# A change to a kernel

A Trainium2 kernel in raw Bass. Each change is traced through the code before it is run; then its result is given, and at the end why.

## The inputs

The reference program's inputs, by name, type and shape:

~~~text
x: float32 [2, 1024, 256]
ctx_1024: float32 [2, 154, 256]
mask_1x1xSxS2_bk1: bool [1, 1, 1024, 154]
L0_xattn_Wq: float32 [256, 1024]
L0_xattn_bq: float32 [1024]
L0_xattn_Wk: float32 [256, 1024]
L0_xattn_bk: float32 [1024]
L0_xattn_Wv: float32 [256, 1024]
L0_xattn_bv: float32 [1024]
L0_xattn_Wo: float32 [1024, 256]
L0_xattn_bo: float32 [256]
L0_ffn_norm_g: float32 [256]
L0_ffn_norm_b: float32 [256]
L0_ffn_slot_g: float32 [256]
L0_ffn_slot_b: float32 [256]
L0_ffn_scale: float32 [1]
L0_ffn_slot_embeds: float32 [16, 64, 256]
L0_ffn_Wg: float32 [16, 256, 512]
L0_ffn_bg: float32 [16, 512]
L0_ffn_Wu: float32 [16, 256, 512]
L0_ffn_bu: float32 [16, 512]
L0_ffn_Wd: float32 [16, 512, 256]
L0_ffn_bd: float32 [16, 256]
~~~

## The kernel

This version passes the check below. Parts that the changes do not touch are left out, as marked.

~~~python
from contextlib import ExitStack
import numpy as np
import concourse.bass as bass
from concourse import mybir
P = 128
F32 = mybir.dt.float32
F32R = mybir.dt.float32r
BF16 = mybir.dt.bfloat16
U8 = mybir.dt.uint8
ALU = mybir.AluOpType
ACT = mybir.ActivationFunctionType
AX = mybir.AxisListType.X
EPS = 1e-5
MASKED = -1e30
PROLOGUE = [("K", 0), ("split", 1), ("zeros",), ("K", 1), ("K", 2), ("K", 3), ("K", 4), ("LN", 0), ("K", 5), ("XN", 0), ("K", 6), ("K", 7), ("split", 2), ("V", 0, 0, 0), ("V", 0, 0, 1), ("xT", 0, 0), ("xT", 0, 1), ("V", 0, 1, 0), ("V", 0, 1, 1), ("mask",), ("Q", 0, 0), ("Q", 0, 1), ("V", 1, 0, 0), ("V", 1, 0, 1), ("V", 1, 1, 0), ("V", 1, 1, 1), ("split", 3)]
LATER_LOGITS_DVE = {"L": 1, "A": 4}
LATER_SLOTS_ACT = {}
LATER_SLOTS_DVE = {}
LATER_SLOTS_POOL = {}
LATER_EXPERTS_ACT = {}
LATER_EXPERTS_DVE = {}
LATER_COMBINE_ACT = {}
LATER_COMBINE_DVE = {}
WARM = 16
LATER_LOGITS = {"E": 4}
SLOTS_HEAD = [("H", 0), ("H", 1), ("D", 0), ("MX", 1, 0), ("MB", 1, 0), ("MX", 1, 1)]
NS, NT, NA = 3, 2, 3
A_LATE = 5
STORE_LAG = 3
LATER_DVE = {"R": 3.5, "T": 0.5}
LATER_ACT = {"S": 2.5, "Q": 0.5}
STEP = "R1 LN S00 PV0 S01 T0 Q0 R0 PV1 Q1 S10 T1 T2 Y0 XN Y1 S11 xT0 xT1"
PASSES = ((0, 0), (1, 0), (0, 1))
def attention_schedule(groups, quads):
    steps = groups * quads
    order = []
    for n in range(steps + 2):
        g, q = divmod(n, quads)
        now, nxt, last, before = n < steps, n + 1 < steps, 1 <= n <= steps, n >= 2
        norm, result = q == 1 and g + 1 < groups, q == 1 and g >= 1
        parts = {"Q0": [("Q", n + 1, 0)] * nxt, "Q1": [("Q", n + 1, 1)] * nxt,
                 "S00": [("S", n, 0, 0)] * now, "S01": [("S", n, 0, 1)] * now,
                 "S10": [("S", n, 1, 0)] * now, "S11": [("S", n, 1, 1)] * now,
                 "R0": [("R", n, 0)] * now, "R1": [("R", n - 1, 1)] * last,
                 "T0": [("T", n - 1, 0)] * last, "T1": [("T", n - 1, 1)] * last, "T2": [("T", n - 1, 2)] * last,
                 "PV0": [("PV", n - 2, 0)] * before, "PV1": [("PV", n - 2, 1)] * before,
                 "LN": [("LN", g + 1)] * norm, "XN": [("XN", g + 1)] * norm,
                 "Y0": [("Y", g - 1, 0)] * result, "Y1": [("Y", g - 1, 1)] * result,
                 "xT0": [("xT", g + 1, 0)] * (q == quads - 2 and g + 1 < groups and now),
                 "xT1": [("xT", g + 1, 1)] * (q == quads - 2 and g + 1 < groups and now)}
        for part in STEP.split():
            order += parts[part]
    return order
def later(order, by):
    at = [i + by.get(ev[0], 0) for i, ev in enumerate(order)]
    return [order[i] for i in sorted(range(len(order)), key=lambda i: (at[i], i))]
def program(nc, io):
    x, ctx, mask = io["x"], io["ctx_1024"], io["mask_1x1xSxS2_bk1"]
    Wq, bq, Wk, bk = (io["L0_xattn_" + n] for n in ("Wq", "bq", "Wk", "bk"))
    Wv, bv, Wo, bo = (io["L0_xattn_" + n] for n in ("Wv", "bv", "Wo", "bo"))
    norm_g, norm_b, slot_g, slot_b = (io["L0_ffn_" + n] for n in ("norm_g", "norm_b", "slot_g", "slot_b"))
    scale, slot_embeds = io["L0_ffn_scale"], io["L0_ffn_slot_embeds"]
    Wg, bg, Wu, bu, Wd, bd = (io["L0_ffn_" + n] for n in ("Wg", "bg", "Wu", "bu", "Wd", "bd"))
    out, logits_dram = io["out"], io["logits"]
    B, N, D = x.shape
    SK = ctx.shape[1]
    DM = Wq.shape[1]
    DH = 64
    E, SLOTS, _ = slot_embeds.shape
    F = Wg.shape[2]
    KD = D // P
    TILES = B * N // P
    TB = N // P
    GROUPS = TILES // 2
    PAIRS = DM // P
    QUADS = PAIRS // 2
    TAIL = SK - P
    PK = 2 * SK
    T4 = 4 * TAIL
    ES = E * SLOTS
    ST = ES // P
    FT = F // P
    DN = D + 2
    assert D == 2 * P and DM == 1024 and ES == 1024 and F == 512 and B == 2 and T4 <= P
    values = [[("V", b, c, 0), ("V", b, c, 1)] for b in range(B) for c in range(2)]
    prologue = [("cT", k) for k in range(KD)] + [("warm", WARM)] + PROLOGUE
    attention = attention_schedule(GROUPS, QUADS)
    last_q, last_y = attention.index(("Q", GROUPS * QUADS - 1, 1)), attention.index(("Y", GROUPS - 1, 0))
    tail = attention[last_q + 1:last_y]
    for t in range(ST):
        at = (t + 1) * len(tail) // ST
        tail.insert(min(at + t, len(tail)), ("seT", t))
    head = attention[:last_q + 1]
    norms = [("SA",)] + [("SB", t) for t in range(ST)]
    for k, ev in enumerate(norms):
        head.insert(head.index(("S", GROUPS // B * QUADS + 1 + k, 0, 0)), ev)
    attention = head + tail + [("N2", 0), ("N2", 1), ("N2", 2), ("x2T", 0)] + attention[last_y:]
    attention_dve = later(attention, LATER_DVE)
    attention_act = later(attention, LATER_ACT)
    logits = []
    for i in range(TILES):
        logits += [("x2T", i + 1)] * (i + 1 < TILES) + [("N2", i + 3)] * (i + 3 < TILES) + [("L", i)]
        logits += [("A", i)] * (i < TILES - A_LATE)
        logits += {TB: [("MX", 0, 0)], TB + 2: [("MB", 0, 0), ("MX", 0, 1)], TB + 4: [("MB", 0, 1)],
                   TB + 5: [("E", 0)], TB + 6: [("E", 1)], TB + 7: [("E", 2)]}.get(i, [])
    logits_act = later(logits, LATER_LOGITS)
    slots = SLOTS_HEAD
    for n in range(B * ST):
        slots += [("H", n + 2)] * (n + 2 < B * ST) + [("E", n + 3)] * (n + 3 < B * ST) + [("D", n + 1)] * (n + 1 < B * ST)
        slots += [("A", TILES - A_LATE + n)] * (n < A_LATE)
        slots += [("MB", 1, 1)] * (n == 0) + [("sT", n)]
    experts = [("GU", 0)]
    for e in range(E):
        experts += [("GU", e + 1)] * (e + 1 < E) + [("HT", e)] + [("EO", e - 1)] * (e >= 1)
    experts.remove(("EO", E - 2))
    experts.remove(("HT", E - 1))
    experts += [("C", 0), ("C", 1), ("HT", E - 1), ("EO", E - 2), ("CT", 0, 0), ("CT", 0, 1), ("EO", E - 1)]
    pieces = [(e, w) for e in range(2) for w in range(3)]
    for kind, e, *_ in experts:
        if e + 2 < E and kind == "GU":
            pieces += [(e + 2, 0), (e + 2, 1)]
        elif e + 2 < E and kind == "EO":
            pieces += [(e + 2, 2)]
    piece_no = {piece: i for i, piece in enumerate(pieces)}
    combine = []
    for i in range(TILES):
        combine += [("CT", i + 1, 0), ("CT", i + 1, 1)] * (i + 1 < TILES) + [("C", i + 2)] * (i + 2 < TILES)
        combine += [("CO", i)]
    acc_no, t_no, s_no, high_no = {}, {}, {}, {}
    for ev in prologue + attention + logits + slots + experts + combine:
        if ev[0] in ("cT", "K", "V", "xT", "Q", "PV", "Y", "seT", "x2T", "MX", "MB", "D", "sT", "HT", "EO", "CO"):
            acc_no[ev] = len(acc_no)
        if ev[0] == "T":
            t_no[ev] = len(t_no)
        if ev[0] == "S":
            s_no[ev] = len(s_no)
        if ev[0] in ("cT", "K", "xT", "Q", "PV", "seT", "x2T", "sT", "HT"):
# ... lines 138 to 140 left out
    def sb(stack, name, shape, dt=F32):
        return stack.enter_context(nc.sbuf_tensor(name, shape, dt))
    def halves(stack, name, shape):
        return [sb(stack, name + "_high", shape, F32R), sb(stack, name + "_low", shape, F32R)]
    def sem(name):
        return top.enter_context(nc.semaphore(name))
# ... lines 147 to 159 left out
    wkq = halves(top, "wkq", [P, KD, DM])
    room = -(-nc.sbuf_base // 32) * 32
    att = ExitStack()
    kbd = sb(att, "kbd", [P, B, 2, PAIRS, PK], F32R)
    def small(name, half, at, shape, dt=F32):
        return nc.alloc_sbuf_tensor_at(name, shape, dt, offset=room + 4 * (half * PAIRS * PK + at))
    bo_b = sb(att, "bo_b", [P, D])
# ... lines 167 to 170 left out
    wvo = halves(att, "wvo", [P, 2 * DM])
# ... lines 172 to 184 left out
    xT = halves(att, "xT", [P, KD, 2 * P])
# ... lines 186 to 190 left out
    wraw = sb(pro, "wraw", [P, 2, 2 * DM])
# ... lines 192 to 220 left out
    at = (ST + 1) * D
# ... lines 222 to 226 left out
    x2f = small("x2f", 1, D, [P, 3, D])
    x2T = [small("x2T_high", 1, 4 * D, [P, 2, KD, P], F32R), small("x2T_low", 1, 6 * D, [P, 2, KD, P], F32R)]
    disp_f = [small("disp_f0", 0, 0, [P, TB, P]), small("disp_f1", 0, TB * P, [P, TB, P]),
              colmax[:, 0].rearrange("p (t n) -> p t n", t=TB)]
    disp0 = [small("disp0_high", 1, 0, [P, TB, P], F32R), small("disp0_low", 1, TB * P, [P, TB, P], F32R)]
    disp = [[disp0[s][:]] + [wkq[s][:, k].rearrange("p (t n) -> p t n", t=TB) for k in range(2)] for s in range(2)]
    ex = ExitStack()
    RAW = 6
    w_raw = sb(ex, "w_raw", [P, RAW, 1024])
    BW = 2 * F + D
    b_raw = sb(ex, "b_raw", [E, BW])
# ... lines 238 to 243 left out
    ex.close()
    w_d = [w[:, :, :].rearrange("p r (f d) -> p r f d", f=FT) for w in wkq]
    b_pick = small("b_pick", 0, 0, [32 + E, E, P], F32R)
    b_row = small("b_row", 1, 0, [32 + E, BW], F32R)
    hid = small("hid", 1, BW, [P, 2, F])
    cb = ExitStack()
    combT = halves(cb, "combT", [P, 2, ST, P])
    cb.close()
    ffn.close()
    ps = top.enter_context(nc.psum_tensor("ps", [P, 8, 512], F32))
    def acc(no):
        return ps[:, NS + NT + no % NA, :]
    d_ctx, d_bk, d_x, d_small, d_mask, d_gain, d_se = (sem(s) for s in (
        "d_ctx", "d_bk", "d_x", "d_small", "d_mask", "d_gain", "d_se"))
    d_w = [sem(f"d_w{i}") for i in range(4)]
    d_w0 = [sem("d_w0_first"), sem("d_w0_second")]
    d_raw = [sem(f"d_raw{i}") for i in range(RAW)]
    d_bias = sem("d_bias")
    d_lst = sem("d_lst")
    d_lld = [sem(f"d_lld{i}") for i in range(3)]
    d_out = [sem(f"d_out{i}") for i in range(2)]
    const_pool, const_dve, mask_ready = sem("const_pool"), sem("const_dve"), sem("mask_ready")
    zeros_ready, bk_ready = sem("zeros_ready"), sem("bk_ready")
    acc_full, acc_high, acc_free = sem("acc_full"), sem("acc_high"), sem("acc_free")
    split_high, split_low, late_low = sem("split_high"), sem("split_low"), sem("late_low")
    v_ready, v_high, v_low = sem("v_ready"), sem("v_high"), sem("v_low")
    cT4_ready = sem("cT4_ready")
    var_ready, rstd_ready, xn_ready, xbo_ready = sem("var_ready"), sem("rstd_ready"), sem("xn_ready"), sem("xbo_ready")
    s_full, s_max, s_exp = sem("s_full"), sem("s_max"), sem("s_exp")
    recip_ready, norm_ready = sem("recip_ready"), sem("norm_ready")
    t_full, t_high, t_free = sem("t_full"), sem("t_high"), sem("t_free")
    mv2_ready, rstd2_ready = sem("mv2_ready"), sem("rstd2_ready")
    dve_step, pool_step = sem("dve_step"), sem("pool_step")
    se_var, se_rstd, se_ready = sem("se_var"), sem("se_rstd"), sem("se_ready")
    x2_centered, x2_ready, x2_high, x2_low = sem("x2_centered"), sem("x2_ready"), sem("x2_high"), sem("x2_low")
    l_full, l_ready, amax_ready, colmax_ready = sem("l_full"), sem("l_ready"), sem("amax_ready"), sem("colmax_ready")
    diag_ready = sem("diag_ready")
    d_shift, d_exp, d_high, d_low, slot_ready = (sem(s) for s in (
        "d_shift", "d_exp", "d_high", "d_low", "slot_ready"))
    w_high, gate_low, up_low, down_low, b_high, b_low = (sem(s) for s in (
        "w_high", "gate_low", "up_low", "down_low", "b_high", "b_low"))
    gu_full, gate_ready, hid_ready = sem("gu_full"), sem("gate_ready"), sem("hid_ready")
    c_ready, ct_full, ct_high, ct_low, out_ready = (sem(s) for s in (
        "c_ready", "ct_full", "ct_high", "ct_low", "out_ready"))
    ATT_END = acc_no[("Y", GROUPS - 1, 1)] + 1
    SLOTS_END = acc_no[("sT", B * ST - 1)] + 1
    EXPERTS_END = acc_no[("EO", E - 1)] + 1
    def wait_used(eng, ev):
        eng.wait_ge(acc_free, acc_no[ev] + 1)
    def wait_done(eng, ev):
        eng.wait_ge(acc_full, acc_no[ev] + 1)
    def weight_piece(e, w):
        return [(w_gu[s][:, e % 2, w] if w < 2 else w_d[s][:, e % 2]) for s in range(2)]
    def weight_half(i, c):
        sizes = [w[:, :, :] if i % 2 == 0 else w[:, :].rearrange("p (k n) -> p k n", k=KD) for w in (wkq, wvo)[i % 2]]
        sizes.append(wraw[:, i % 2].rearrange("p (k n) -> p k n", k=KD))
        return [w[:, :, c * 512:(c + 1) * 512] for w in sizes]
    def key_blocks(p, src):
        keys = src[:, 0:B * SK].rearrange("p (b s) -> p b s", b=B)
        return [(slice(0, DH), slice(0, SK), keys[0:DH]), (slice(DH, P), slice(SK, PK), keys[DH:P])]
    def prologue_over(eng):
        eng.wait_ge(late_low, 6)
        eng.wait_ge(v_low, 2 * B)
        eng.wait_ge(mask_ready, 1)
        wait_done(eng, ("V", B - 1, 1, 1))
    block = top.enter_context(nc.Block())
    @block.sync
    def _(sp):
# ... lines 312 to 314 left out
        def load_weights(i):
            if i >= 2:
                sp.wait_ge(split_high, 2 * (i - 1))
                sp.wait_ge(*((split_low, 2) if i == 2 else (late_low, 2)))
            k = weights[i].shape[1]
            if i == 0:
                for c in range(2):
                    sp.dma_start(weight_half(0, c)[2], weights[0][:, :, c * 512:(c + 1) * 512]).then_inc(d_w0[c], 16)
                return
            sp.dma_start(wraw[:, i % 2].rearrange("p (k n) -> p k n", k=k), weights[i]).then_inc(d_w[i], 16)
        load_weights(0)
        sp.dma_start(bk_c[:], bk.rearrange("(m p) -> p m", p=P)).then_inc(d_bk, 16)
# ... lines 327 to 332 left out
        sp.dma_start(bo_b[:], bo.unsqueeze(0).to_broadcast([P, D])).then_inc(d_small, 16)
        sp.dma_start(mask_u8[:], mask.rearrange("a b (t p) k -> p (a b t) k", p=P)).then_inc(d_mask, 16)
        sp.dma_start(x1[:, 2:TILES], x_t[:, 2:TILES]).then_inc(d_x, 16)
        load_weights(3)
# ... lines 337 to 344 left out
        for i in range(TILES):
            sp.wait_ge(l_ready, i + 1)
            sp.dma_start(l_t[:, i], lsb[:, i]).then_inc(d_lst, 16)
        sp.wait_ge(d_shift, ST)
        sp.wait_ge(colmax_ready, TB)
        sp.wait_ge(amax_ready, TB)
        sp.wait_ge(d_lst, 16 * TILES)
        for bias, at in ((bg, 0), (bu, F), (bd, 2 * F)):
            sp.dma_start(b_raw[:, at:at + bias.shape[1]], bias).then_inc(d_bias, 16)
        for i, (e, w) in enumerate(pieces):
            if i >= RAW:
                sp.wait_ge(w_high, i - RAW + 1)
                e0, w0 = pieces[i - RAW]
                sp.wait_ge((gate_low, up_low, down_low)[w0], e0 + 1)
            view = (Wg, Wu, Wd)[w][e].rearrange("(k p) n -> p k n", p=P)
            sp.dma_start(w_raw[:, i % RAW].rearrange("p (k n) -> p k n", k=view.shape[1]), view)\
                .then_inc(d_raw[i % RAW], 16)
        out_t = out.rearrange("b (t p) d -> p (b t) d", p=P)
        sp.wait_ge(acc_free, SLOTS_END)
        for i in range(TILES + STORE_LAG):
            if i < TILES:
                if i >= 3:
                    sp.wait_ge(ct_full, 2 * (i - 2))
                sp.dma_start(lraw[:, i % 3], l_t[:, i]).then_inc(d_lld[i % 3], 16)
            if i >= STORE_LAG:
                o = i - STORE_LAG
                sp.wait_ge(out_ready, o + 1)
                sp.dma_start(out_t[:, o], outb[:, o % 2]).then_inc(d_out[o % 2], 16)
# ... lines 373 to 375 left out
    def _(pool):
        steps = [0]
        def link(ins):
            steps[0] += 1
            ins.then_inc(pool_step, 1)
            pool.wait_ge(pool_step, steps[0])
# ... lines 382 to 394 left out
        def step(ev):
# ... lines 396 to 399 left out
            elif ev[0] == "split":
                for c in range(2):
                    high, low, raw = weight_half(ev[1], c)
                    pool.wait_ge(split_high, 2 * ev[1] + c + 1)
                    pool.tensor_tensor(low, raw, high, ALU.subtract).then_inc(late_low, 1)
            elif ev[0] == "LN":
                g = ev[1]
# ... lines 407 to 439 left out
            elif ev[0] == "SA":
                pool.wait_ge(se_var, 1)
                link(pool.tensor_tensor(srs[:, 0], smv[:, :, 1], eps[:, 0:1].to_broadcast([P, ST]), ALU.add))
                pool.tensor_tensor(srs[:, 1], srs[:, 0], mhalf[:], ALU.pow).then_inc(se_rstd, 1)
            elif ev[0] == "N2":
                i = ev[1]
                pool.wait_ge(x2_centered, i + 1)
# ... lines 447 to 449 left out
                pool.tensor_tensor(x2f[:, i % 3], x2f[:, i % 3], shift[:], ALU.add).then_inc(x2_ready, 1)
            elif ev[0] == "x2T":
                i = ev[1]
                pool.wait_ge(x2_high, i + 1)
                pool.tensor_tensor(x2[1][:, i, 0:D], x2f[:, i % 3], x2[0][:, i, 0:D], ALU.subtract).then_inc(x2_low, 1)
            elif ev[0] == "E":
                n = ev[1]
                b, t = divmod(n, ST)
                wait_used(pool, ("MB", b, 1))
                if n < 3:
                    wait_done(pool, ("MX", 0, 1))
                    wait_used(pool, ("seT", ST - 1))
                else:
                    pool.wait_ge(d_low, n - 2)
                pool.tensor_tensor(disp_f[n % 3][:], lsb[:, b * TB:(b + 1) * TB, t * P:(t + 1) * P],
                                   nb_b[:, b, t * P:(t + 1) * P].unsqueeze(1).to_broadcast([P, TB, P]), ALU.add)\
                    .then_inc(d_shift, 1)
        for ev in prologue + attention + logits + later(slots, LATER_SLOTS_POOL):
            step(ev)
        wait_used(pool, ("D", B * ST - 1))
        for e, w in pieces:
            if w == 1:
                continue
            i = piece_no[e, w]
            pool.wait_ge(w_high, i + 1)
            high, low = weight_piece(e, w)
            pool.tensor_tensor(low, w_raw[:, i % RAW].rearrange("p (k n) -> p k n", k=KD if w == 0 else FT), high,
                               ALU.subtract).then_inc(gate_low if w == 0 else down_low, 1)
    @block.scalar
    def _(act):
        def high_half(ev, dst, src, bias=0.0):
            wait_done(act, ev)
            act.activation(dst, src, ACT.Identity, bias=bias).then_inc(acc_high, 1)
        def split_weights(i):
            if i:
                act.wait_ge(d_w[i], 16)
            if i >= 2:
                wait_done(act, ("K", PAIRS - 1) if i == 2 else ("V", B - 1, 1, 1))
            for c in range(2):
                high, _, raw = weight_half(i, c)
                if i == 0:
                    act.wait_ge(d_w0[c], 16)
                act.activation(high, raw, ACT.Identity, scale=DH ** -0.5 if i == 0 else 1.0).then_inc(split_high, 1)
        def weights_high(e, w):
            i = piece_no[e, w]
            act.wait_ge(d_raw[i % RAW], 16 * (i // RAW + 1))
            if e >= 2:
                act.wait_ge(gu_full, e - 1) if w < 2 else wait_done(act, ("EO", e - 2))
            act.copy(weight_piece(e, w)[0],
                     w_raw[:, i % RAW].rearrange("p (k n) -> p k n", k=KD if w < 2 else FT)).then_inc(w_high, 1)
        split_weights(0)
        act.wait_ge(bk_ready, 1)
        def step(ev):
# ... lines 503 to 571 left out
            elif ev[0] == "E":
                n = ev[1]
                act.wait_ge(d_shift, n + 1)
                act.activation(disp_f[n % 3][:], disp_f[n % 3][:], ACT.Exp).then_inc(d_exp, 1)
            elif ev[0] == "H":
                n = ev[1]
# ... lines 578 to 581 left out
                else:
                    act.wait_ge(l_full, TILES)
                act.wait_ge(d_exp, n + 1)
                act.copy(disp[0][n % 3], disp_f[n % 3][:]).then_inc(d_high, 1)
            elif ev[0] == "sT":
                b, t = divmod(ev[1], ST)
# ... lines 588 to 601 left out
            elif ev[0] == "HT":
                e = ev[1]
                high_half(ev, hT[0][:, e % 2].rearrange("p f s -> p (f s)"), acc(no))
            elif ev[0] == "EO" and ev[1] + 2 < E:
                weights_high(ev[1] + 2, 2)
            elif ev[0] == "C":
                i = ev[1]
                act.wait_ge(d_lld[i % 3], 16 * (i // 3 + 1))
                act.activation(lraw[:, i % 3], lraw[:, i % 3], ACT.Exp, bias=neg_amax[:, i:i + 1],
                               accum_out=csum[:, i:i + 1]).then_inc(c_ready, 1)
            elif ev[0] == "CT":
                _, i, c = ev
                k = 2 * i + c
                act.wait_ge(ct_full, k + 1)
                if k == 0:
                    for low in (gate_low, up_low, down_low):
                        act.wait_ge(low, E)
                    act.wait_ge(w_high, 3 * E)
                if i >= 2:
                    wait_done(act, ("CO", i - 2))
                act.copy(combT[0][:, i % 2, 4 * c:4 * c + 4].rearrange("p t n -> p (t n)"), ps[:, k % 4, :])\
                    .then_inc(ct_high, 1)
        for ev in prologue + attention_act + logits_act + later(slots, LATER_SLOTS_ACT):
            step(ev)
        wait_done(act, ("D", B * ST - 1))
        act.wait_ge(d_lst, 16 * TILES)
        weights_high(0, 0)
        weights_high(0, 1)
        act.wait_ge(d_bias, 48)
        act.wait_ge(const_dve, 3)
        act.copy(b_row[0:E], b_raw[:]).then_inc(b_high, 1)
        for e, w in pieces[2:6]:
            weights_high(e, w)
        for ev in later(experts, LATER_EXPERTS_ACT) + later(combine, LATER_COMBINE_ACT):
            step(ev)
    @block.vector
    def _(dve):
        steps = [0]
        def link(ins):
            steps[0] += 1
            ins.then_inc(dve_step, 1)
            dve.wait_ge(dve_step, steps[0])
        def low_half(ev, dst, src, high, bias=None):
            dve.wait_ge(acc_high, high_no[ev] + 1)
            if bias is None:
                dve.tensor_tensor(dst, src, high, ALU.subtract).then_inc(acc_free, 1)
            else:
                dve.scalar_tensor_tensor(out=dst, in0=src, scalar=bias, in1=high, op0=ALU.add, op1=ALU.subtract)\
                    .then_inc(acc_free, 1)
        dve.memset(eps[:], EPS)
        dve.memset(mhalf[:], -0.5)
        dve.memset(ones[:], 1.0).then_inc(const_dve, 1)
        def weights_low(e):
            i = piece_no[e, 1]
            high, low = weight_piece(e, 1)
            dve.wait_ge(w_high, i + 1)
            dve.tensor_tensor(low, w_raw[:, i % RAW].rearrange("p (k n) -> p k n", k=KD), high, ALU.subtract)\
                .then_inc(up_low, 1)
        dve.wait_ge(d_bk, 16)
        dve.tensor_scalar(bk_c[:], bk_c[:], DH ** -0.5, None, ALU.mult).then_inc(bk_ready, 1)
        for c in range(2):
            high, low, raw = weight_half(0, c)
            dve.wait_ge(split_high, c + 1)
            dve.scalar_tensor_tensor(out=low, in0=raw, scalar=DH ** -0.5, in1=high, op0=ALU.mult,
                                     op1=ALU.subtract).then_inc(split_low, 1)
        dve.wait_ge(bk_ready, 1)
        dve.wait_ge(const_pool, 2)
        def step(ev):
            no = acc_no.get(ev)
            if ev[0] == "cT":
                k = ev[1]
                low_half(ev, cT[1][:, k], acc(no)[:, 0:B * SK].rearrange("p (b s) -> p b s", b=B), cT[0][:, k])
                if k == KD - 1:
# ... lines 675 to 679 left out
                    ins.then_inc(cT4_ready, 1)
            elif ev[0] == "mask":
                dve.wait_ge(d_mask, 16)
                dve.tensor_scalar(maskb[:], mask_u8[:], MASKED, None, ALU.mult).then_inc(mask_ready, 1)
# ... lines 684 to 690 left out
            elif ev[0] == "V":
                _, b, c, t = ev
                m = 4 * b + 2 * c + t
                if t == 0:
                    src = acc(no).rearrange("p (q a d) -> p q a d", q=4, a=2)
                    view = [v[:, b, 4 * c:4 * c + 4, :].rearrange("p q (a d) -> p q a d", a=3)[:, :, 0:3:2] for v in vm]
                    dve.wait_ge(v_high, m + 1)
                    dve.tensor_tensor(view[1], src, view[0], ALU.subtract).then_inc(acc_free, 1)
                else:
                    wait_done(dve, ev)
# ... lines 701 to 706 left out
                    dve.tensor_tensor(vt[1][:, b, 2 * c:2 * c + 2, :], v_f[:], vt[0][:, b, 2 * c:2 * c + 2, :],
                                      ALU.subtract).then_inc(v_low, 1)
                    dve.wait_ge(v_low, m // 2 + 1)
                    dve.engine_nop().then_inc(acc_free, 1)
            elif ev[0] == "LN":
                g = ev[1]
                dve.wait_ge(d_x, 16 if g == 0 else 32)
                for j in range(2):
                    ins = dve.bn_stats(bst[:, j], x1[:, 2 * g + j])
# ... lines 716 to 719 left out
            elif ev[0] == "XN":
# ... lines 721 to 723 left out
                if g:
                    wait_done(dve, ("xT", g - 1, 1))
                for j in range(2):
                    ins = dve.tensor_scalar(xn[:, j], x1[:, 2 * g + j], bmv[:, j, 0:1], rstd[:, 1, j:j + 1],
# ... lines 728 to 748 left out
            elif ev[0] == "T":
# ... lines 750 to 755 left out
                dve.tensor_tensor(pT[1][0:rows, n % 2, 2 * t:2 * t + tiles],
                                  ps[0:rows, NS + k % NT, 0:tiles * 2 * P].rearrange("p (t n) -> p t n", t=tiles),
                                  pT[0][0:rows, n % 2, 2 * t:2 * t + tiles], ALU.subtract).then_inc(t_free, 1)
            elif ev[0] == "PV":
                _, n, pp = ev
# ... lines 761 to 793 left out
            elif ev[0] == "N2":
                i = ev[1]
                dve.wait_ge(rstd2_ready, i // 2 + 1)
                if i >= 3:
                    wait_done(dve, ("x2T", i - 3))
                    dve.wait_ge(x2_high, i - 2)
                    dve.wait_ge(x2_low, i - 2)
                dve.tensor_scalar(x2f[:, i % 3], x1[:, i], mv2[:, i, 0:1], rstd2[:, i:i + 1],
                                  ALU.subtract, ALU.mult).then_inc(x2_centered, 1)
            elif ev[0] == "x2T":
                i = ev[1]
# ... lines 805 to 821 left out
            elif ev[0] == "MX":
                _, b, c = ev
                wait_done(dve, ev)
                if (b, c) != (0, 0):
                    wait_done(dve, ("MB", (2 * b + c - 1) // 2, (c + 1) % 2))
                part_nb = nb[:, 4 * c:4 * c + 4]
                dve.tensor_reduce(part_nb, acc(no).rearrange("p (t n) -> p t n", t=4), AX, ALU.max, negate=True)\
# ... lines 829 to 836 left out
            elif ev[0] == "H":
                n = ev[1]
                dve.wait_ge(d_high, n + 1)
                if n == 0:
                    dve.wait_ge(l_full, TILES)
                dve.tensor_tensor(disp[1][n % 3], disp_f[n % 3][:], disp[0][n % 3], ALU.subtract).then_inc(d_low, 1)
            elif ev[0] == "D":
                n = ev[1]
# ... lines 845 to 886 left out
            elif ev[0] == "CT":
                _, i, c = ev
                k = 2 * i + c
                dve.wait_ge(ct_high, k + 1)
                at = (slice(None), i % 2, slice(4 * c, 4 * c + 4))
                dve.tensor_tensor(combT[1][at].rearrange("p t n -> p (t n)"), ps[:, k % 4, :],
                                  combT[0][at].rearrange("p t n -> p (t n)"), ALU.subtract).then_inc(ct_low, 1)
            elif ev[0] == "CO":
                i = ev[1]
                no = acc_no[ev]
                wait_done(dve, ev)
                if i >= 2:
                    dve.wait_ge(d_out[i % 2], 16 * (i // 2))
                dve.wait_ge(dve_step, steps[0])
                dve.scalar_tensor_tensor(out=outb[:, i % 2], in0=acc(no)[:, 0:D], scalar=crec[:, i:i + 1],
                                         in1=x1[:, i], op0=ALU.mult, op1=ALU.add).then_inc(out_ready, 1)
                dve.wait_ge(out_ready, i + 1)
                dve.engine_nop().then_inc(acc_free, 1)
        for ev in prologue + attention_dve + later(logits, LATER_LOGITS_DVE) + later(slots, LATER_SLOTS_DVE):
            step(ev)
        dve.wait_ge(d_lst, 16 * TILES)
        dve.memset(b_row[:].bitcast(F32), 0.0)
        rows = slice(0, 32 + E)
        dve.tensor_tensor(b_pick[:], ident[rows, 0:E].unsqueeze(2).to_broadcast([32 + E, E, P]),
                          ident[rows, 32:32 + E].unsqueeze(2).to_broadcast([32 + E, E, P]), ALU.add)\
            .then_inc(const_dve, 1)
        weights_low(0)
        dve.wait_ge(const_dve, 3)
        dve.wait_ge(b_high, 1)
        dve.tensor_tensor(b_row[32:32 + E], b_raw[:], b_row[0:E], ALU.subtract).then_inc(b_low, 1)
        weights_low(1)
        for ev in later(experts, LATER_EXPERTS_DVE) + later(combine, LATER_COMBINE_DVE):
            step(ev)
    @block.tensor
    def _(pe):
        def bank(ev):
            no = acc_no[ev]
            if no >= NA:
                pe.wait_ge(acc_free, no - NA + 1)
            return acc(no)
        pe.wait_ge(const_pool, 1)
        pe.wait_ge(d_ctx, 32)
        def step(ev):
# ... lines 930 to 975 left out
            elif ev[0] == "Q":
# ... lines 977 to 979 left out
                dst = bank(ev)
                wait_used(pe, ("xT", g, 1))
                if n <= QUADS:
                    pe.wait_ge(late_low, 3 + p // 4)
# ... lines 984 to 988 left out
            elif ev[0] == "S":
# ... lines 990 to 993 left out
                if s_i == 0:
                    pe.wait_ge(mask_ready, 1)
                    wait_used(pe, ("K", PAIRS - 1))
                    pe.wait_ge(zeros_ready, 1)
                if s_i >= NS:
                    pe.wait_ge(s_exp, s_i - NS + 1)
                wait_used(pe, ("Q", n, pp))
                dst = ps[:, s_i % NS, 0:PK]
# ... lines 1002 to 1007 left out
            elif ev[0] == "T":
                _, n, t = ev
                k = t_no[ev]
                if k >= NT:
                    pe.wait_ge(t_free, k - NT + 1)
                pe.wait_ge(norm_ready, 2 * n + 1 + (t > 0))
                for j in range(2):
# ... lines 1015 to 1037 left out
            elif ev[0] == "Y":
                _, g, j = ev
                dst = bank(ev)
                for p in range(PAIRS):
                    if p >= PAIRS - 2:
                        wait_used(pe, ("PV", QUADS * g + QUADS - 1, p - PAIRS + 2))
                    if g == 0 and p == 0:
                        pe.wait_ge(late_low, 6)
# ... lines 1046 to 1063 left out
            elif ev[0] == "L":
                i = ev[1]
                wait_used(pe, ("x2T", i))
                if i >= 2:
                    pe.wait_ge(l_ready, i - 1)
# ... lines 1069 to 1093 left out
            elif ev[0] == "D":
                n = ev[1]
                b = n // ST
                dst = bank(ev)
                pe.wait_ge(d_low, n + 1)
                if n == 0:
                    pe.wait_ge(x2_low, TILES)
                    pe.wait_ge(const_dve, 2)
                for r, (s, m) in enumerate(PASSES):
                    for i in range(TB):
                        ins = pe.matmul(dst[:, 0:DN], disp[s][n % 3][:, i], x2[m][:, b * TB + i],
                                        start=(r == 0 and i == 0), stop=(r == 2 and i == TB - 1))
                ins.then_inc(acc_full, 1)
            elif ev[0] == "sT":
# ... lines 1108 to 1113 left out
            elif ev[0] == "GU":
                e = ev[1]
                if e >= 2:
                    pe.wait_ge(hid_ready, e - 1)
                if e == 0:
                    pe.wait_ge(acc_free, SLOTS_END)
                    pe.wait_ge(l_ready, TILES)
                banks = [ps[:, 2 * (e % 2) + w, :] for w in range(2)]
                for w, dst in enumerate(banks):
                    pe.wait_ge(w_high, piece_no[e, w] + 1)
                    for r, (s, m) in enumerate(PASSES):
                        if m == 1:
                            pe.wait_ge((gate_low, up_low)[w], e + 1)
                        for k in range(KD):
                            pe.matmul(dst, sT[s][:, k, e].rearrange("p b s -> p (b s)"), w_gu[m][:, e % 2, w, k],
                                      start=(r == 0 and k == 0), stop=False)
                if e == 0:
                    pe.wait_ge(b_low, 1)
                for w, dst in enumerate(banks):
                    ins = pe.matmul(dst, b_pick[:, e], b_row[:, w * F:(w + 1) * F], start=False, stop=True)
                ins.then_inc(gu_full, 1)
            elif ev[0] == "HT":
# ... lines 1136 to 1140 left out
                ins.then_inc(acc_full, 1)
            elif ev[0] == "EO":
                e = ev[1]
                dst = bank(ev)
                wait_used(pe, ("HT", e))
                pe.wait_ge(down_low, e + 1)
                pe.matmul(dst[:, 0:D], b_pick[:, e], b_row[:, 2 * F:BW], start=True, stop=False)
                for r, (s, m) in enumerate(PASSES):
                    for f in range(FT):
                        ins = pe.matmul(dst[:, 0:D], hT[s][:, e % 2, f], w_d[m][:, e % 2, f],
# ... lines 1151 to 1164 left out
            elif ev[0] == "CO":
# ... lines 1166 to 1168 left out
                pe.wait_ge(ct_low, 2 * i + 2)
                wait_used(pe, ("EO", E - 1))
                for r, (s, m) in enumerate(PASSES):
                    for t in range(ST):
# ... lines 1173 to 1175 left out
        for ev in prologue + attention + logits + slots + experts + combine:
            step(ev)
    top.close()
_INS = ['x', 'ctx_1024', 'mask_1x1xSxS2_bk1', 'L0_xattn_Wq', 'L0_xattn_bq', 'L0_xattn_Wk', 'L0_xattn_bk',
# ... lines 1180 to 1182 left out
def kernel(**inputs):
# ... lines 1184 to 1189 left out
    for name in _INS:
        a = _np.ascontiguousarray(inputs[name])
        arrays[f"in_{name}_dram"] = a
        io[name] = nc.dram_tensor(f"in_{name}_dram", a.shape, _mybir.dt.from_np(a.dtype), kind="ExternalInput").ap()
    shape = inputs["x"].shape
    slots = inputs["L0_ffn_slot_embeds"].shape
    io["out"] = nc.dram_tensor("out_0_dram", shape, _mybir.dt.float32, kind="ExternalOutput").ap()
    io["logits"] = nc.dram_tensor("logits_dram", (shape[0] * shape[1], slots[0] * slots[1]),
# ... lines 1198 to 1202 left out
~~~

## The check

Each version is built for the chip and then run in the instruction-level simulator with its race detector on. The run must end, and the outputs must be finite and agree with the reference within bounds. A version can fail by a data race, a semaphore race, a deadlock, NaN or inf, wrong values, a read of memory that it has not written, or a refusal by the build. The simulator fills memory that was never written with NaN and refuses most reads of bytes that still belong to an earlier tile. The race detector takes semaphore waits and drains, with what follows from them, as order. Queue order serves between TensorE's matmuls and transposes, except in the row-tile case below; on another engine it does not order a compute instruction's write after an earlier compute instruction's read, whatever the distance. It also counts as data races, when nothing orders them, two engines on one PSUM bank and 32-partition quadrant, reads included; two matmuls from different row tiles of one tiling mode into one bank and quadrant; and two Pool instructions in which different Q7 cores both read or both write the same 16 partitions, the cores being counted from each operand's start partition. A wait on an engine's compute instruction covers its earlier compute instructions. Most reads of SBUF or PSUM bytes last written under another tensor's name are refused, padding included.

## Change 1, to the kernel above

~~~diff
--- before.py
+++ after.py
@@ -1,5 +1,4 @@
 from contextlib import ExitStack
-import numpy as np
 import concourse.bass as bass
 from concourse import mybir
 P = 128
@@ -12,24 +11,23 @@
 AX = mybir.AxisListType.X
 EPS = 1e-5
 MASKED = -1e30
-PROLOGUE = [("K", 0), ("split", 1), ("zeros",), ("K", 1), ("K", 2), ("K", 3), ("K", 4), ("LN", 0), ("K", 5), ("XN", 0), ("K", 6), ("K", 7), ("split", 2), ("V", 0, 0, 0), ("V", 0, 0, 1), ("xT", 0, 0), ("xT", 0, 1), ("V", 0, 1, 0), ("V", 0, 1, 1), ("mask",), ("Q", 0, 0), ("Q", 0, 1), ("V", 1, 0, 0), ("V", 1, 0, 1), ("V", 1, 1, 0), ("V", 1, 1, 1), ("split", 3)]
-LATER_LOGITS_DVE = {"L": 1, "A": 4}
-LATER_SLOTS_ACT = {}
-LATER_SLOTS_DVE = {}
-LATER_SLOTS_POOL = {}
-LATER_EXPERTS_ACT = {}
-LATER_EXPERTS_DVE = {}
-LATER_COMBINE_ACT = {}
-LATER_COMBINE_DVE = {}
+NS, NT, NA = 3, 2, 3
 WARM = 16
-LATER_LOGITS = {"E": 4}
-SLOTS_HEAD = [("H", 0), ("H", 1), ("D", 0), ("MX", 1, 0), ("MB", 1, 0), ("MX", 1, 1)]
-NS, NT, NA = 3, 2, 3
-A_LATE = 5
-STORE_LAG = 3
+PROLOGUE = [
+    ('K', 0), ('split', 1), ('zeros',), ('K', 1), ('K', 2), ('K', 3), ('K', 4), ('LN', 0), ('K', 5), ('XN', 0),
+    ('K', 6), ('K', 7), ('split', 2), ('V', 0, 0, 0), ('V', 0, 0, 1), ('xT', 0, 0), ('xT', 0, 1), ('V', 0, 1, 0),
+    ('V', 0, 1, 1), ('mask',), ('Q', 0, 0), ('Q', 0, 1), ('V', 1, 0, 0), ('V', 1, 0, 1), ('V', 1, 1, 0),
+    ('V', 1, 1, 1), ('split', 3),
+]
+STEP = "R1 LN S00 PV0 S01 T0 Q0 R0 PV1 Q1 S10 T1 T2 Y0 XN Y1 S11 xT0 xT1"
 LATER_DVE = {"R": 3.5, "T": 0.5}
 LATER_ACT = {"S": 2.5, "Q": 0.5}
-STEP = "R1 LN S00 PV0 S01 T0 Q0 R0 PV1 Q1 S10 T1 T2 Y0 XN Y1 S11 xT0 xT1"
+N2_AT = 20
+A_LATE = 5
+SLOTS_HEAD = [("H", 0), ("H", 1), ("D", 0), ("MX", 1, 0), ("MB", 1, 0), ("MX", 1, 1)]
+LATER_SLOTS_ACT = {("E", 0): 4, ("E", 1): 4, ("E", 2): 4}
+LATER_SLOTS_DVE = {"L": 1, "A": 4}
+STORE_LAG = 3
 PASSES = ((0, 0), (1, 0), (0, 1))
 def attention_schedule(groups, quads):
     steps = groups * quads
@@ -52,7 +50,7 @@
             order += parts[part]
     return order
 def later(order, by):
-    at = [i + by.get(ev[0], 0) for i, ev in enumerate(order)]
+    at = [i + by.get(ev, by.get(ev[0], 0)) for i, ev in enumerate(order)]
     return [order[i] for i in sorted(range(len(order)), key=lambda i: (at[i], i))]
 def program(nc, io):
     x, ctx, mask = io["x"], io["ctx_1024"], io["mask_1x1xSxS2_bk1"]
@@ -82,8 +80,9 @@
     FT = F // P
     DN = D + 2
     assert D == 2 * P and DM == 1024 and ES == 1024 and F == 512 and B == 2 and T4 <= P
-    values = [[("V", b, c, 0), ("V", b, c, 1)] for b in range(B) for c in range(2)]
     prologue = [("cT", k) for k in range(KD)] + [("warm", WARM)] + PROLOGUE
+    assert {ev for ev in PROLOGUE if ev[0] in "KV"} == {("K", p) for p in range(PAIRS)} | {
+        ("V", b, c, t) for b in range(B) for c in range(2) for t in range(2)}
     attention = attention_schedule(GROUPS, QUADS)
     last_q, last_y = attention.index(("Q", GROUPS * QUADS - 1, 1)), attention.index(("Y", GROUPS - 1, 0))
     tail = attention[last_q + 1:last_y]
@@ -94,7 +93,8 @@
     norms = [("SA",)] + [("SB", t) for t in range(ST)]
     for k, ev in enumerate(norms):
         head.insert(head.index(("S", GROUPS // B * QUADS + 1 + k, 0, 0)), ev)
-    attention = head + tail + [("N2", 0), ("N2", 1), ("N2", 2), ("x2T", 0)] + attention[last_y:]
+    tail = tail[:N2_AT] + [("N2", 0), ("N2", 1), ("N2", 2)] + tail[N2_AT:] + [("x2T", 0)]
+    attention = head + tail + attention[last_y:]
     attention_dve = later(attention, LATER_DVE)
     attention_act = later(attention, LATER_ACT)
     logits = []
@@ -103,8 +103,7 @@
         logits += [("A", i)] * (i < TILES - A_LATE)
         logits += {TB: [("MX", 0, 0)], TB + 2: [("MB", 0, 0), ("MX", 0, 1)], TB + 4: [("MB", 0, 1)],
                    TB + 5: [("E", 0)], TB + 6: [("E", 1)], TB + 7: [("E", 2)]}.get(i, [])
-    logits_act = later(logits, LATER_LOGITS)
-    slots = SLOTS_HEAD
+    slots = list(SLOTS_HEAD)
     for n in range(B * ST):
         slots += [("H", n + 2)] * (n + 2 < B * ST) + [("E", n + 3)] * (n + 3 < B * ST) + [("D", n + 1)] * (n + 1 < B * ST)
         slots += [("A", TILES - A_LATE + n)] * (n < A_LATE)
@@ -250,6 +249,7 @@
     combT = halves(cb, "combT", [P, 2, ST, P])
     cb.close()
     ffn.close()
+    assert NS + NT + NA == 8 and NA <= 4
     ps = top.enter_context(nc.psum_tensor("ps", [P, 8, 512], F32))
     def acc(no):
         return ps[:, NS + NT + no % NA, :]
@@ -278,26 +278,28 @@
     x2_centered, x2_ready, x2_high, x2_low = sem("x2_centered"), sem("x2_ready"), sem("x2_high"), sem("x2_low")
     l_full, l_ready, amax_ready, colmax_ready = sem("l_full"), sem("l_ready"), sem("amax_ready"), sem("colmax_ready")
     diag_ready = sem("diag_ready")
-    d_shift, d_exp, d_high, d_low, slot_ready = (sem(s) for s in (
-        "d_shift", "d_exp", "d_high", "d_low", "slot_ready"))
-    w_high, gate_low, up_low, down_low, b_high, b_low = (sem(s) for s in (
-        "w_high", "gate_low", "up_low", "down_low", "b_high", "b_low"))
+    d_shift, d_exp, d_high, d_low = (sem(s) for s in ("d_shift", "d_exp", "d_high", "d_low"))
+    w_high, first_low, gate_low, up_low, down_low, b_high, b_low = (sem(s) for s in (
+        "w_high", "first_low", "gate_low", "up_low", "down_low", "b_high", "b_low"))
     gu_full, gate_ready, hid_ready = sem("gu_full"), sem("gate_ready"), sem("hid_ready")
     c_ready, ct_full, ct_high, ct_low, out_ready = (sem(s) for s in (
         "c_ready", "ct_full", "ct_high", "ct_low", "out_ready"))
     ATT_END = acc_no[("Y", GROUPS - 1, 1)] + 1
     SLOTS_END = acc_no[("sT", B * ST - 1)] + 1
-    EXPERTS_END = acc_no[("EO", E - 1)] + 1
     def wait_used(eng, ev):
         eng.wait_ge(acc_free, acc_no[ev] + 1)
     def wait_done(eng, ev):
         eng.wait_ge(acc_full, acc_no[ev] + 1)
+    def low_made(e, w):
+        if w == 0:
+            return (first_low, e + 1) if e < 2 else (gate_low, e - 1)
+        return (up_low if w == 1 else down_low), e + 1
     def weight_piece(e, w):
         return [(w_gu[s][:, e % 2, w] if w < 2 else w_d[s][:, e % 2]) for s in range(2)]
     def weight_half(i, c):
-        sizes = [w[:, :, :] if i % 2 == 0 else w[:, :].rearrange("p (k n) -> p k n", k=KD) for w in (wkq, wvo)[i % 2]]
-        sizes.append(wraw[:, i % 2].rearrange("p (k n) -> p k n", k=KD))
-        return [w[:, :, c * 512:(c + 1) * 512] for w in sizes]
+        parts = [w[:, :, :] if i % 2 == 0 else w[:, :].rearrange("p (k n) -> p k n", k=KD) for w in (wkq, wvo)[i % 2]]
+        parts.append(wraw[:, i % 2].rearrange("p (k n) -> p k n", k=KD))
+        return [w[:, :, c * 512:(c + 1) * 512] for w in parts]
     def key_blocks(p, src):
         keys = src[:, 0:B * SK].rearrange("p (b s) -> p b s", b=B)
         return [(slice(0, DH), slice(0, SK), keys[0:DH]), (slice(DH, P), slice(SK, PK), keys[DH:P])]
@@ -355,7 +357,7 @@
             if i >= RAW:
                 sp.wait_ge(w_high, i - RAW + 1)
                 e0, w0 = pieces[i - RAW]
-                sp.wait_ge((gate_low, up_low, down_low)[w0], e0 + 1)
+                sp.wait_ge(*low_made(e0, w0))
             view = (Wg, Wu, Wd)[w][e].rearrange("(k p) n -> p k n", p=P)
             sp.dma_start(w_raw[:, i % RAW].rearrange("p (k n) -> p k n", k=view.shape[1]), view)\
                 .then_inc(d_raw[i % RAW], 16)
@@ -464,11 +466,11 @@
                 pool.tensor_tensor(disp_f[n % 3][:], lsb[:, b * TB:(b + 1) * TB, t * P:(t + 1) * P],
                                    nb_b[:, b, t * P:(t + 1) * P].unsqueeze(1).to_broadcast([P, TB, P]), ALU.add)\
                     .then_inc(d_shift, 1)
-        for ev in prologue + attention + logits + later(slots, LATER_SLOTS_POOL):
+        for ev in prologue + attention + logits + slots:
             step(ev)
         wait_used(pool, ("D", B * ST - 1))
         for e, w in pieces:
-            if w == 1:
+            if w == 1 or (w == 0 and e < 2):
                 continue
             i = piece_no[e, w]
             pool.wait_ge(w_high, i + 1)
@@ -614,14 +616,14 @@
                 k = 2 * i + c
                 act.wait_ge(ct_full, k + 1)
                 if k == 0:
-                    for low in (gate_low, up_low, down_low):
-                        act.wait_ge(low, E)
+                    for w in range(3):
+                        act.wait_ge(*low_made(E - 1, w))
                     act.wait_ge(w_high, 3 * E)
                 if i >= 2:
                     wait_done(act, ("CO", i - 2))
                 act.copy(combT[0][:, i % 2, 4 * c:4 * c + 4].rearrange("p t n -> p (t n)"), ps[:, k % 4, :])\
                     .then_inc(ct_high, 1)
-        for ev in prologue + attention_act + logits_act + later(slots, LATER_SLOTS_ACT):
+        for ev in prologue + attention_act + later(logits + slots, LATER_SLOTS_ACT):
             step(ev)
         wait_done(act, ("D", B * ST - 1))
         act.wait_ge(d_lst, 16 * TILES)
@@ -632,7 +634,7 @@
         act.copy(b_row[0:E], b_raw[:]).then_inc(b_high, 1)
         for e, w in pieces[2:6]:
             weights_high(e, w)
-        for ev in later(experts, LATER_EXPERTS_ACT) + later(combine, LATER_COMBINE_ACT):
+        for ev in experts + combine:
             step(ev)
     @block.vector
     def _(dve):
@@ -652,11 +654,12 @@
         dve.memset(mhalf[:], -0.5)
         dve.memset(ones[:], 1.0).then_inc(const_dve, 1)
         def weights_low(e):
-            i = piece_no[e, 1]
-            high, low = weight_piece(e, 1)
-            dve.wait_ge(w_high, i + 1)
-            dve.tensor_tensor(low, w_raw[:, i % RAW].rearrange("p (k n) -> p k n", k=KD), high, ALU.subtract)\
-                .then_inc(up_low, 1)
+            for w in ((0, 1) if e < 2 else (1,)):
+                i = piece_no[e, w]
+                high, low = weight_piece(e, w)
+                dve.wait_ge(w_high, i + 1)
+                dve.tensor_tensor(low, w_raw[:, i % RAW].rearrange("p (k n) -> p k n", k=KD), high, ALU.subtract)\
+                    .then_inc(up_low if w else first_low, 1)
         dve.wait_ge(d_bk, 16)
         dve.tensor_scalar(bk_c[:], bk_c[:], DH ** -0.5, None, ALU.mult).then_inc(bk_ready, 1)
         for c in range(2):
@@ -902,7 +905,7 @@
                                          in1=x1[:, i], op0=ALU.mult, op1=ALU.add).then_inc(out_ready, 1)
                 dve.wait_ge(out_ready, i + 1)
                 dve.engine_nop().then_inc(acc_free, 1)
-        for ev in prologue + attention_dve + later(logits, LATER_LOGITS_DVE) + later(slots, LATER_SLOTS_DVE):
+        for ev in prologue + attention_dve + later(logits + slots, LATER_SLOTS_DVE):
             step(ev)
         dve.wait_ge(d_lst, 16 * TILES)
         dve.memset(b_row[:].bitcast(F32), 0.0)
@@ -915,7 +918,7 @@
         dve.wait_ge(b_high, 1)
         dve.tensor_tensor(b_row[32:32 + E], b_raw[:], b_row[0:E], ALU.subtract).then_inc(b_low, 1)
         weights_low(1)
-        for ev in later(experts, LATER_EXPERTS_DVE) + later(combine, LATER_COMBINE_DVE):
+        for ev in experts + combine:
             step(ev)
     @block.tensor
     def _(pe):
@@ -1123,7 +1126,7 @@
                     pe.wait_ge(w_high, piece_no[e, w] + 1)
                     for r, (s, m) in enumerate(PASSES):
                         if m == 1:
-                            pe.wait_ge((gate_low, up_low)[w], e + 1)
+                            pe.wait_ge(*low_made(e, w))
                         for k in range(KD):
                             pe.matmul(dst, sT[s][:, k, e].rearrange("p b s -> p (b s)"), w_gu[m][:, e % 2, w, k],
                                       start=(r == 0 and k == 0), stop=False)
~~~

### Trace

1. The diff in order.
- Drops `import numpy as np`; regroups constants; adds `N2_AT = 20`; folds the four later-dicts for logits and slots into `LATER_SLOTS_ACT` and `LATER_SLOTS_DVE`.
- `later` now looks up the whole event first.
- Drops `values`; asserts the K and V sets of PROLOGUE.
- Moves `("N2", 0..2)` to index 20 of `tail` (buffer x2f, semaphores x2_centered and x2_ready).
- Drops `logits_act`; copies SLOTS_HEAD; asserts the bank counts.
- Removes semaphore slot_ready and constant EXPERTS_END; adds first_low and `low_made`.
- SP, ACT and PE waits on gate lows go through `low_made`; Pool skips gate pieces with e < 2; DVE `weights_low` takes them (w_raw, w_gu[1]).
- ACT and DVE run `later(logits + slots, ...)`; empty shifts are dropped.

2. Names and asserts. Printed code uses `_np`, not `np`, and never uses slot_ready, EXPERTS_END or values. NS+NT+NA = 3+2+3 = 8. PROLOGUE has K 0..7 (PAIRS = 1024/128 = 8) and all eight V events. `ev[0] in "KV"` is a substring test: "split", "LN", "xT" and "mask" are not substrings. Both asserts hold. Semaphores: one out, one in.

3. `by.get(ev, by.get(ev[0], 0))`: events are tuples and the old keys are strings, so LATER_DVE and LATER_ACT shift exactly as before.

4. Size of `tail`. TB+7 must be a real index, so TILES = 16 fits, with GROUPS 8, QUADS 4 and 32 steps. After Q(31,1) in n=30: S10, T1, T2, S11 (4). n=31: R1 S00 PV0 S01 T0 R0 PV1 S10 T1 T2 S11 (11). n=32: R1 PV0 T0 PV1 T1 T2 (6). n=33: PV0 PV1 (2), then Y. That is 23, plus eight seT = 31. Index 20 lies inside, and some seT events now follow N2.

5. Can N2 stall at its new place? DVE N2 waits `rstd2_ready, i // 2 + 1`, so 1, 1, 2, served by groups 0 and 1. Y(1) comes about n=13 (g=3, q=1), far earlier. For i < 3 there is no x2T wait. Pool N2 waits `x2_centered, i + 1`, produced by DVE at the same list place; DVE delays only R and T, and N2 needs neither. Events ahead of N2 on Pool are ahead of it in the common order too, so no printed cycle forms.

6. Does the earlier x2f write strike live bytes? x2f is `small("x2f", 1, D, ...)`, floats 256..1023 of kbd's second block, which is kbd[:, 0, 1], batch 0. Batch 0 scores end with S(15); DVE has passed R events beyond that, so those reads are over. The slot embeddings matter more, since seT is unfinished. Their placement is partly left out. The printed guard `wait_used(pool, ("seT", ST - 1))` stands before E writes disp_f; disp_f0 and disp_f1 lie in block 0. That fits embeddings in block 0, away from x2f, but does not prove it. Pool's gain lines in N2 are also left out. This remains a residual doubt, with no conflict in printed lines.

7. ACT order. Relative indices: L13 -1, E0 0, x2T15 1, L14 2, E1 3, L15 4, E2 5, H0 6, H1 7, D0 8, MX10 9. Shifted E0 = 4, E1 = 7, E2 = 9; ties go to the lower index. Result: L14, E0, L15, H0, E1, H1, D0, E2, MX10, ..., H2. Does H find its exp? H0 waits d_exp 1 after E0; H1 waits 2 after E1; H2 waits 3 after E2. Each increment precedes its wait on the same queue.

8. Does D0 ahead of E2 on ACT close a loop? PE D0 waits `d_low, 1`, x2_low 16 and const_dve 2. d_low 1 comes from DVE H0, which needs d_high 1 from ACT H0, already issued. Pool E0..E2 need MB(0,1), MX(0,1) and seT only, and Pool E3 needs d_low 1. Nothing there needs ACT E2. PE D1 needs d_low 2, thus ACT E1 and H1, both before D0 on ACT. No cycle. H0's l_full 16 is met because L15 precedes it on ACT and PE.

9. DVE order. L15 moves from 4 to 5 and stays before E2, as before. A0..A10 keep their shift of 4 without crossing the boundary. New: A11..A15 slide four places. A11 (place 3 of trip n=0) lands at 7, after sT0 and H3. A15 belongs to n=4 and stays well before sT15. SP's `amax_ready, TB` asks only for the eighth A, which is in logits. w_raw is 6*1024 floats per partition and is first written after that wait. `link` counts at emission, so dve_step targets follow the new order.

10. Is neg_amax ready for C? ACT reads it in C without waiting on amax_ready in the printed line. Before that, GU waits `acc_free, SLOTS_END`, which includes DVE's sT15, issued after A15; ACT meets PE results from later events. A wait on an engine's compute instruction covers its earlier compute instructions, so the slid A events remain ordered.

11. first_low counts. DVE `weights_low(0)` runs w=0 then w=1: first_low 1, up_low 1. `weights_low(1)`: first_low 2, up_low 2. For e ≥ 2, `(1,)` restores the old single piece. Pool begins gate pieces at e=2: gate_low 1 = e-1; e=3 gives 2; last e=E-1 gives E-2, as `low_made(E - 1, 0)` asks. Each semaphore has one incrementing engine. All printed uses of gate_low are converted.

12. Start-up. DVE increments const_dve to 3, then waits w_high 1 and 2; ACT raises both before its own const_dve wait. ACT then makes b_high and pieces 2..5, giving w_high 6. DVE needs 4 and 5 for (1,0) and (1,1). SP issues pieces 0..5 without a slot wait; piece 6 needs first_low 1 and piece 9 needs first_low 2. Piece 8 needs down_low 1, which Pool gives after w_high 3. No loop.

13. Gate-low bytes. DVE writes w_gu[1][:, 0..1, 0], formerly written by Pool after `wait_used(pool, ("D", B * ST - 1))`. DVE now waits w_high, and ACT raised it only after D15 was done and d_lst was full. D15 done implies d_low 16, hence Pool's last lsb read. DVE's own A reads are covered through sT waits, because PE sT depends on DVE work after A15. At e=2 ACT waits `gu_full, 1` before the high copy and Pool waits w_high, so GU(0)'s read of DVE's low ends before Pool overwrites it.

14. Combine: at k == 0 ACT waits gate_low E-2, up_low E, down_low E. DVE's gate reads of w_raw precede up_low E on the same engine, so that wait covers them. The operand is [P, KD, 512], fp32 in SBUF, two SBUF inputs at partition 0; the Trainium skill's VectorE page lists different start quadrants as the danger, and these match.

15. Forecast: the riskiest new access is DVE's low gate write to w_gu[1], closed by `dve.wait_ge(w_high, i + 1)` behind ACT's wait on D15. The remaining risk is the left-out placement near x2f and the gain loads. No printed line gives a fault, so a pass is expected.

Verdict before the run: it passes the check (chance of passing: 84 in 100).

### Result

The version passed the check.

## Why change 1 passed

A near version deadlocked:

~~~text
DeadlockException: Deadlock detected!
simulate(): machine quiescent with 46 timeline(s) still parked — deadlock:
  core 0 I-140: parked on SemWait { wait: SyncWait { sync_type: semaphore, id: 174, ant_name: Some("w_high"), wait_mode: sem_ge_imm, wait_value: Some(1), wait_reg: None }, receive_overhead_ns: 0 }
  core 0 I-2299: parked on SemWait { wait: SyncWait { sync_type: semaphore, id: 170, ant_name: Some("d_exp"), wait_mode: sem_ge_imm, wait_value: Some(9), wait_reg: None }, receive_overhead_ns: 8 }
[cut]
~~~

From that version to this one (the hunks that bear on the fault; 10 others are left out):

~~~diff
--- before.py
+++ after.py
@@ -13,21 +12,21 @@
 EPS = 1e-5
 MASKED = -1e30
-N2_AT = 20
-PROLOGUE = [("K", 0), ("split", 1), ("zeros",), ("K", 1), ("K", 2), ("K", 3), ("K", 4), ("LN", 0), ("K", 5), ("XN", 0), ("K", 6), ("K", 7), ("split", 2), ("V", 0, 0, 0), ("V", 0, 0, 1), ("xT", 0, 0), ("xT", 0, 1), ("V", 0, 1, 0), ("V", 0, 1, 1), ("mask",), ("Q", 0, 0), ("Q", 0, 1), ("V", 1, 0, 0), ("V", 1, 0, 1), ("V", 1, 1, 0), ("V", 1, 1, 1), ("split", 3)]
-LATER_SLOTS_DVE = {"L": 1, "A": 4}
-LATER_SLOTS_POOL = {}
-LATER_EXPERTS_ACT = {}
-LATER_EXPERTS_DVE = {}
-LATER_COMBINE_ACT = {}
-LATER_COMBINE_DVE = {}
+NS, NT, NA = 3, 2, 3
 WARM = 16
-LATER_SLOTS_ACT = {"E": 4}
-SLOTS_HEAD = [("H", 0), ("H", 1), ("D", 0), ("MX", 1, 0), ("MB", 1, 0), ("MX", 1, 1)]
-NS, NT, NA = 3, 2, 3
-A_LATE = 5
-STORE_LAG = 3
+PROLOGUE = [
+    ('K', 0), ('split', 1), ('zeros',), ('K', 1), ('K', 2), ('K', 3), ('K', 4), ('LN', 0), ('K', 5), ('XN', 0),
+    ('K', 6), ('K', 7), ('split', 2), ('V', 0, 0, 0), ('V', 0, 0, 1), ('xT', 0, 0), ('xT', 0, 1), ('V', 0, 1, 0),
+    ('V', 0, 1, 1), ('mask',), ('Q', 0, 0), ('Q', 0, 1), ('V', 1, 0, 0), ('V', 1, 0, 1), ('V', 1, 1, 0),
+    ('V', 1, 1, 1), ('split', 3),
+]
+STEP = "R1 LN S00 PV0 S01 T0 Q0 R0 PV1 Q1 S10 T1 T2 Y0 XN Y1 S11 xT0 xT1"
 LATER_DVE = {"R": 3.5, "T": 0.5}
 LATER_ACT = {"S": 2.5, "Q": 0.5}
-STEP = "R1 LN S00 PV0 S01 T0 Q0 R0 PV1 Q1 S10 T1 T2 Y0 XN Y1 S11 xT0 xT1"
+N2_AT = 20
+A_LATE = 5
+SLOTS_HEAD = [("H", 0), ("H", 1), ("D", 0), ("MX", 1, 0), ("MB", 1, 0), ("MX", 1, 1)]
+LATER_SLOTS_ACT = {("E", 0): 4, ("E", 1): 4, ("E", 2): 4}
+LATER_SLOTS_DVE = {"L": 1, "A": 4}
+STORE_LAG = 3
 PASSES = ((0, 0), (1, 0), (0, 1))
 def attention_schedule(groups, quads):
@@ -52,5 +51,5 @@
     return order
 def later(order, by):
-    at = [i + by.get(ev[0], 0) for i, ev in enumerate(order)]
+    at = [i + by.get(ev, by.get(ev[0], 0)) for i, ev in enumerate(order)]
     return [order[i] for i in sorted(range(len(order)), key=lambda i: (at[i], i))]
 def program(nc, io):
~~~

The order of ACT's E and H events could break most easily. ACT's H(n) waits `act.wait_ge(d_exp, n + 1)`, and only ACT's own E(n) raises d_exp, so E(n) must precede H(n) on that queue.

The passing version shifts only `("E", 0)`, `("E", 1)` and `("E", 2)`, and `by.get(ev, by.get(ev[0], 0))` leaves every later E in place. E(0), E(1) and E(2) land at 4, 7 and 9, while H(0), H(1) and H(2) stand at 6, 7 and 12. The tie at 7 goes to E(1), which has the lower index.

The near version had `{"E": 4}`, which moved all E events. In trip 4 (`H6 E7 D5 A15 sT4`), E(7) ties with H(7) and wins. Trip 5 has no A, so it holds four events (`H7 E8 D6 sT5`). E(8) moves from place 1 to 5 and H(8) stands at 4. ACT then waits for d_exp 9, which only its own later E(8) would give. The message shows `d_exp` parked at 9. The wait on `w_high` 1 follows, since ACT never reaches `weights_high(0, 0)`. The rule comes from the code; the message confirms the value. In the earlier passing kernel the E shift was applied to `logits` alone.

On a chip. No chip run of this version is shown, and a pass in the simulator leaves that open.

The trace in hindsight. Step 7 decided it: its merged ACT order is right for E0 to E2. It did not say that E8 and later must not be shifted by 4, which the near version's fault turns on, and step 15 named DVE's low gate write as the riskiest access instead.

Step 5 is false: "Y(1) comes about n=13 (g=3, q=1)". `("Y", g - 1, 0)` with q == 1 gives Y(1) at g = 2, n = 9. The conclusion stands, as n = 9 is earlier still.

Step 5's "served by groups 0 and 1", step 6's placement, step 8's l_full argument and step 13's sT dependence rested on left-out lines. Step 4's TILES = 16 is an inference. The pass settles the doubt over x2f and the slot embeddings in the simulator only.

To carry over. When a per-kind shift is extended over a longer merged event list, recompute the position of each event against the wait on the same queue that needs it, in the shortest trip too, not just in the first trips.
